# A change to a kernel

A Trainium2 kernel in raw Bass. Each change is traced through the code before it is run; then its result is given, and at the end why.

## The inputs

From the reference program:

~~~python
kernel_name = 'mk_xattn_ffn_d4_seqx_r8_a59b2f'
~~~

The reference program's inputs, by name, type and shape:

~~~text
x: float32 [32, 128, 128]
ctx_1024: float32 [32, 128, 128]
L0_xattn_Wg: float32 [128, 8]
L0_xattn_bg: float32 [8]
L0_xattn_W1: float32 [8, 128, 512]
L0_xattn_b1: float32 [8, 512]
L0_xattn_W2: float32 [8, 512, 128]
L0_xattn_b2: float32 [8, 128]
L0_ffn_centroids: float32 [8, 128]
L0_ffn_routing_bias: float32 [8]
L0_ffn_Wfc_r: float32 [8, 512, 128]
L0_ffn_Wproj_r: float32 [8, 128, 512]
L0_ffn_Wfc_sh: float32 [2, 512, 128]
L0_ffn_Wproj_sh: float32 [2, 128, 512]
L1_xattn_Wq: float32 [128, 128]
L1_xattn_bq: float32 [128]
L1_xattn_Wk: float32 [128, 128]
L1_xattn_bk: float32 [128]
L1_xattn_Wv: float32 [128, 128]
L1_xattn_bv: float32 [128]
L1_xattn_Wo: float32 [128, 128]
L1_xattn_bo: float32 [128]
L1_ffn_gate_w: float32 [8, 128]
L1_ffn_fc1_w: float32 [8, 512, 128]
L1_ffn_fc1_b: float32 [8, 1, 512]
L1_ffn_fc2_w: float32 [8, 512, 128]
L1_ffn_fc2_b: float32 [8, 1, 128]
L2_xattn_w_concat: float32 [128, 128]
L2_ffn_weight: float32 [128, 128]
L2_ffn_bias: float32 [128]
L3_xattn_Wq: float32 [16, 128, 8]
L3_xattn_Wk: float32 [16, 128, 8]
L3_xattn_Wv: float32 [16, 128, 8]
L3_xattn_Wo: float32 [128, 128]
L3_ffn_router_w: float32 [32, 128]
L3_ffn_router_bias: float32 [32]
L3_ffn_gate_w: float32 [32, 128, 128]
L3_ffn_up_w: float32 [32, 128, 128]
L3_ffn_down_w: float32 [32, 128, 128]
L3_ffn_sgate_w: float32 [512, 128]
L3_ffn_sup_w: float32 [512, 128]
L3_ffn_sdown_w: float32 [128, 512]
~~~

## The kernel

This version passes the check below. Parts that the changes do not touch are left out, as marked.

~~~python
from contextlib import ExitStack
import numpy as np
import concourse.bass as bass
from concourse import mybir
F32 = mybir.dt.float32
F32R = mybir.dt.float32r
BF16 = mybir.dt.bfloat16
F16 = mybir.dt.float16
FP8 = mybir.dt.float8e4
U32 = mybir.dt.uint32
ALU = mybir.AluOpType
ACT = mybir.ActivationFunctionType
AX = mybir.AxisListType
D = 128
TILES = 32
N = TILES * D
CH = 512
CHUNKS = N // CH
TPC = CH // D
PAIRS = CHUNKS // 2
EPS = 1e-5
EP = 40
MAXE = 36
# ... lines 24 to 30 stand in the diff
        self.sem, self.base, self.per, self.slots = sem, base, per, slots
        self.credit = per * slots
    def done(self, i):
        return i * self.per + (self.base + self.per * (1 + self.slots))
    def free(self, i):
        return i * self.per + (self.base + self.per)
class Chain:
    def __init__(self, sem):
        self.sem, self.count = sem, 0
    def __call__(self, eng, instruction):
        self.count += 1
        instruction.then_inc(self.sem, 1)
        eng.wait_ge(self.sem, self.count)
class Core:
    def __init__(self, nc, ctx):
        self.nc, self.ctx, self.counters, self.chains = nc, ctx, {}, {}
        self.passed = ctx.enter_context(nc.semaphore("s_passed"))
    def sb(self, name, shape, dt=F32, ctx=None):
        return (ctx or self.ctx).enter_context(self.nc.sbuf_tensor(name, shape, dt))
    def ps(self, name, ctx, shape=(128, CH), dt=F32):
        return ctx.enter_context(self.nc.psum_tensor(name, list(shape), dt))
    def counter(self, name, items, per=1, slots=2):
        if name not in self.counters:
            self.counters[name] = [self.ctx.enter_context(self.nc.semaphore(f"s_{name}")), 0]
        sem, base = self.counters[name]
        self.counters[name][1] += (items + slots) * per
        return Counter(sem, base, per, slots)
    def chain(self, name):
        if name not in self.chains:
            self.chains[name] = Chain(self.ctx.enter_context(self.nc.semaphore(f"s_{name}")))
        return self.chains[name]
def cols(i, n=CH):
    return bass.ds(i * n, n)
def mm3(pe, out, ah, al, bh, bl, start=True, stop=True):
    pe.matmul(out, ah, bh, start=start, stop=False)
    pe.matmul(out, ah, bl, start=False, stop=False)
# ... lines 67 to 72 stand in the diff
        stage = k.sb("ctx_stage", [128, 2, CH], F32, here)
        wr = k.sb("router_w", [D, 8], F32, here)
        br = k.sb("router_b", [128, 8], F32, here)
        ps = [k.ps(f"ps_logit{u}", here) for u in range(2)]
        loaded = k.counter("loaded", 4, 16)
# ... lines 78 to 82 left out
        made = k.chain("constants")
        block = here.enter_context(nc.Block())
        @block.sync
        def _(sp):
            sp.nop().then_inc(loaded.sem, loaded.credit)
            for a in arrived:
                sp.nop().then_inc(a.sem, a.credit)
            sp.dma_start(wr[:], router_w).then_inc(loaded.sem, 16)
            sp.dma_start(br[:], router_b.partition_broadcast(128)).then_inc(loaded.sem, 16)
            with sp.Fori(0, PAIRS) as it:
                for u in range(2):
                    c = it * 2 + u
                    sp.wait_ge(low.sem, low.free(c))
                    sp.sem_inc(k.passed, 1)
                    sp.wait_ge(scored.sem, scored.free(c))
                    sp.sem_inc(k.passed, 1)
                    sp.dma_start(stage[:, u], ctxT[:, cols(c)]).then_inc(arrived[u].sem, 16)
            sp.dma_start(k.X[:, :N // 2], x[:, :N // 2]).then_inc(loaded.sem, 16)
            sp.dma_start(k.X[:, N // 2:], x[:, N // 2:]).then_inc(loaded.sem, 16)
            sp.wait_ge(loaded.sem, loaded.done(3))
        @block.gpsimd
        def _(pool):
            made(pool, pool.memset(k.ident[:], 0.0))
# ... lines 106 to 116 stand in the diff
                dve.nop().then_inc(s.sem, s.credit)
            dve.wait_ge(loaded.sem, loaded.done(1))
            with dve.Fori(0, PAIRS) as it:
                for u in range(2):
                    c = it * 2 + u
                    dve.wait_ge(arrived[u].sem, arrived[u].done(it))
                    hi, lo = (k.context[:, cols(c, TPC), part, :] for part in range(2))
# ... lines 124 to 128 left out
                    dve.tensor_tensor(
                        logits[:, cols(c, TPC * 8)].rearrange("p (t e) -> p t e", e=8),
                        ps[u][:, :TPC * 8].rearrange("p (t e) -> p t e", e=8),
                        br[:].unsqueeze(1).to_broadcast([128, TPC, 8]), ALU.add).then_inc(kept.sem, 1)
        @block.tensor
        def _(pe):
            pe.nop().then_inc(scored.sem, scored.credit)
            pe.wait_ge(loaded.sem, loaded.done(1))
            with pe.Fori(0, PAIRS) as it:
                for u in range(2):
                    c = it * 2 + u
                    pe.wait_ge(arrived[u].sem, arrived[u].done(it))
                    pe.wait_ge(kept.sem, kept.free(c))
                    for t in range(TPC):
# ... lines 143 to 149 stand in the diff
        bst = k.sb(f"{name}_bst", [128, 2, TPC, 6], F32, here)
        agg = k.sb(f"{name}_agg", [128, 2, TPC, 2], F32, here)
        mv = k.sb(f"{name}_mv", [128, TILES * 2], F32, here)
        var = k.sb(f"{name}_var", [128, TILES], F32, here)
        std = k.sb(f"{name}_std", [128, TILES], F32, here)
        rstd = k.sb(f"{name}_rstd", [128, TILES], F32, here)
# ... lines 156 to 181 left out
        if router:
            wr_dram, br_dram, E, logits = router
# ... lines 184 to 196 left out
        loaded = k.counter("loaded", n_loads, 16) if n_loads else None
        block = here.enter_context(nc.Block())
        if n_loads:
            @block.sync
            def _(sp):
                sp.nop().then_inc(loaded.sem, loaded.credit)
                if router:
                    sp.dma_start(wr[:], wr_dram).then_inc(loaded.sem, 16)
                    if br_dram is not None:
                        sp.dma_start(br[:], br_dram.partition_broadcast(128)).then_inc(loaded.sem, 16)
                if quant:
                    sp.dma_start(wf[:], w_dram).then_inc(loaded.sem, 16)
                    sp.dma_start(bq[:], b_dram).then_inc(loaded.sem, 16)
                sp.wait_ge(loaded.sem, loaded.done(n_loads - 1))
        @block.scalar
        def _(act):
# ... lines 213 to 238 left out
        def _(pe):
# ... lines 240 to 250 left out
            if n_loads:
                pe.wait_ge(loaded.sem, loaded.done(n_loads - 1))
            if quant:
                pe.wait_ge(wquant.sem, wquant.done(0))
            with pe.Fori(0, PAIRS) as it:
# ... lines 256 to 262 left out
                for u in range(2):
                    c = it * 2 + u
                    if router:
                        pe.wait_ge(taken.sem, taken.done(c))
                        pe.wait_ge(kept.sem, kept.free(c))
                        for t in range(TPC):
                            last = pe.matmul(psl[u][:, E * t:E * t + E], xs[:, u, D * t:D * t + D], wr[:],
                                             start=True, stop=True, skip_group_check=True)
                        last.then_inc(scored.sem, 1)
                    if quant:
# ... lines 273 to 278 stand in the diff
                pool.nop().then_inc(xn_added.sem, xn_added.credit)
                with pool.Fori(0, PAIRS) as it:
                    for u in range(2):
                        c = it * 2 + u
                        pool.wait_ge(normed.sem, normed.done(c))
                        pool.tensor_tensor(k.X[:, cols(c)], k.X[:, cols(c)],
                                                        xn[:, u].rearrange("p t d -> p (t d)"), ALU.add) \
                                                            .then_inc(xn_added.sem, 1)
        @block.vector
        def _(dve):
            for s in (added, stats, merged, kept_mv, var_eps, inverted, normed, high, low, kept, wquant):
                dve.nop().then_inc(s.sem, s.credit)
            if n_loads:
                dve.wait_ge(loaded.sem, loaded.done(n_loads - 1))
# ... lines 293 to 369 left out
def finish_phase(k, out):
    nc = k.nc
    with ExitStack() as here:
# ... lines 373 to 378 left out
        block = here.enter_context(nc.Block())
        @block.scalar
        def _(act):
            act.nop().then_inc(staged.sem, staged.credit)
            with act.Fori(0, PAIRS) as it:
                for u in range(2):
                    c = it * 2 + u
                    act.wait_ge(returned.sem, returned.free(c))
                    act.sem_inc(k.passed, 1)
                    act.activation(ystage[:, u], k.Y[:, cols(c)], ACT.Copy).then_inc(staged.sem, 1)
        @block.tensor
        def _(pe):
            pe.nop().then_inc(returned.sem, returned.credit)
            with pe.Fori(0, PAIRS) as it:
                for u in range(2):
                    c = it * 2 + u
                    pe.wait_ge(staged.sem, staged.done(c))
                    pe.wait_ge(added.sem, added.free(c))
                    for t in range(TPC):
                        last = pe.transpose(psa[u][:, D * t:D * t + D], ystage[:, u, D * t:D * t + D], k.ident[:])
                    last.then_inc(returned.sem, 1)
        @block.vector
        def _(dve):
            dve.nop().then_inc(added.sem, added.credit)
            with dve.Fori(0, PAIRS) as it:
                for u in range(2):
                    c = it * 2 + u
                    dve.wait_ge(returned.sem, returned.done(c))
                    dve.tensor_tensor(k.X[:, cols(c)], k.X[:, cols(c)], psa[u][:], ALU.add).then_inc(added.sem, 1)
        @block.sync
        def _(sp):
            sp.nop().then_inc(stored.sem, stored.credit)
            with sp.Fori(0, PAIRS) as it:
                for u in range(2):
                    c = it * 2 + u
                    sp.wait_ge(added.sem, added.done(c))
                    sp.sem_inc(k.passed, 1)
                    sp.dma_start(out[:, cols(c)], k.X[:, cols(c)]).then_inc(stored.sem, 16)
            sp.wait_ge(stored.sem, stored.done(CHUNKS - 1))
def route_phase(k, name, E, top, logits, rule, shared=0, bias=None, cap=None):
    nc = k.nc
    W = TILES * E
    with ExitStack() as here:
# ... lines 422 to 430 left out
        psc = [k.ps(f"{name}_psc{u}", here, (128, CH), BF16) for u in range(2)]
        br = k.sb(f"{name}_br", [128, E], F32, here) if bias is not None else None
        loaded = k.counter("loaded", 1, 16) if bias is not None else None
# ... lines 434 to 452 left out
        block = here.enter_context(nc.Block())
# ... lines 454 to 456 left out
        def _(sp):
            if bias is not None:
                sp.nop().then_inc(loaded.sem, loaded.credit)
                sp.dma_start(br[:], bias.partition_broadcast(128)).then_inc(loaded.sem, 16)
                sp.wait_ge(loaded.sem, loaded.done(0))
        @block.gpsimd
        def _(pool):
            pool.nop().then_inc(ready.sem, ready.credit)
            for e in range(E):
                last = pool.memset(rev[:, e:e + 1], float(E - e))
            const(pool, last)
            if cap is not None:
                const(pool, pool.memset(ones[:], 1.0))
                const(pool, pool.affine_select(out=before[:], in_=ones[:], compare_op=ALU.is_gt, fill=0.0,
                                               base=0, pattern=[[1, 128]], channel_multiplier=-1))
            const(pool, pool.memset(parts[:], 0.0))
            if shared:
                const(pool, pool.memset(parts[:, :, 0, E:E + shared], 1.0))
            pool.nop().then_inc(ready.sem, 1)
        @block.scalar
        def _(act):
# ... lines 478 to 498 left out
        def _(pe):
            for s in (pturned, counted):
                pe.nop().then_inc(s.sem, s.credit)
            if cap is not None:
                pe.wait_ge(ready.sem, ready.done(0))
                pe.wait_ge(masks_ready.sem, masks_ready.done(0))
                pe.matmul(ps_in[:, :top * W], before[:], bits[:], start=True, stop=True)
                pe.matmul(ps_all[:, :top * W], ones[:], bits[:], start=True, stop=True).then_inc(counted.sem, 1)
            with pe.Fori(0, PAIRS) as it:
                for u in range(2):
                    c = it * 2 + u
                    pe.wait_ge(pstaged.sem, pstaged.done(c))
                    pe.wait_ge(pkept.sem, pkept.free(c))
                    for t in range(TPC):
                        last = pe.transpose(psc[u][:3 * EP, D * t:D * t + D], pstage[:, u, t], k.identb[:])
                    last.then_inc(pturned.sem, 1)
        @block.vector
        def _(dve):
# ... lines 517 to 560 left out
            if cap is not None:
# ... lines 562 to 565 left out
                src, dst, s = total[0], total[1], E
                while s < top * W:
                    link(dve, dve.tensor_copy(dst[:, :s], src[:, :s]))
                    link(dve, dve.tensor_tensor(dst[:, s:], src[:, s:], src[:, :top * W - s], ALU.add))
                    src, dst, s = dst, src, 2 * s
# ... lines 571 to 589 left out
def moe_phase(k, name, E, kind, w_dram, b1_dram=None, b2_dram=None):
# ... lines 591 to 595 left out
    Q = WC // 4
    HB = CH if glu else 2 * CH
# ... lines 598 to 602 left out
    with ExitStack() as here:
# ... lines 604 to 614 left out
        psc = [k.ps(f"{name}_psc{u}", here) for u in range(2)]
# ... lines 616 to 618 left out
        loaded = k.counter("loaded", 2 if b1_dram is not None else 0, 16)
# ... lines 620 to 633 left out
        block = here.enter_context(nc.Block())
        def sweep(eng, step):
            with eng.Fori(0, half - 1) as i:
                for j in range(STEPS):
                    step(i, j, False)
            for j in range(STEPS):
                step(half - 1, j, True)
# ... lines 641 to 645 left out
        def _(sp):
            sp.nop().then_inc(loaded.sem, loaded.credit)
            for a in arrived:
                sp.nop().then_inc(a.sem, a.credit)
            if b1_dram is not None:
                sp.dma_start(b1[:], b1_dram).then_inc(loaded.sem, 16)
                sp.dma_start(b2[:], b2_dram).then_inc(loaded.sem, 16)
            with sp.Fori(0, half) as i:
                for v in range(2):
                    sp.wait_ge(wsplit.sem, wsplit.free(i * 8 + (4 * v + 3)))
                    sp.sem_inc(k.passed, 1)
                    sp.dma_start(raw[:, v], w_dram[:, bass.ds(i * (2 * WC) + v * WC, WC)]) \
                        .then_inc(arrived[v].sem, 16)
        @block.gpsimd
        def _(pool):
# ... lines 661 to 664 left out
            def split(i, v, q):
                n = i * 8 + (4 * v + q)
                part = slice(q * Q, q * Q + Q)
# ... lines 668 to 675 left out
            def step(i, j, last):
# ... lines 677 to 689 left out
                pool.tensor_tensor(k.Y[:, c * CH:c * CH + CH], k.Y[:, c * CH:c * CH + CH], yt[:, j % 2],
                                              ALU.add).then_inc(summed.sem, 1)
            sweep(pool, step)
        @block.tensor
        def _(pe):
            for s in (first, second, bcast):
                pe.nop().then_inc(s.sem, s.credit)
            def up(i, j):
# ... lines 698 to 702 left out
                for p in range(PER):
# ... lines 704 to 708 left out
                    for f in range(2):
                        w = slice((2 * p + f) * D, (2 * p + f) * D + D)
                        last = mm3(pe, bank[:, f * CH:f * CH + CH], wh[:, v, w], wl[:, v, w], xh, xl)
                    last.then_inc(first.sem, 1)
            def down(i, j):
# ... lines 714 to 720 stand in the diff
                    pe.wait_ge(hsplit.sem, hsplit.done(i * (PER * STEPS) + (PER * j + p)))
                    for f in range(2 if PER == 2 else 1):
                        n = 2 * p + f
                        w = slice(W1 + n * D, W1 + n * D + D)
                        h = slice(n * CH, n * CH + CH)
# ... lines 726 to 738 left out
        def _(act):
            for s in (shared, gated) + ((hhigh,) if glu else (hidden,)):
                act.nop().then_inc(s.sem, s.credit)
            if b1_dram is not None:
                act.wait_ge(loaded.sem, loaded.done(1))
# ... lines 744 to 784 left out
        def _(dve):
# ... lines 786 to 789 left out
            def front(i, j):
# ... lines 791 to 797 left out
                for p in range(PER):
                    n = i * (PER * STEPS) + (PER * j + p)
                    part = slice(p * HB, p * HB + HB)
# ... lines 801 to 811 left out
            def weigh(i, j):
# ... lines 813 to 816 left out
                if b1_dram is not None:
                    dve.scalar_tensor_tensor(yt[:, j % 2], psy[j % 2][:],
                                                         b2[:, bass.ds(i * 2 + j // CHUNKS, 1)], share[:, j % 2],
                                                         ALU.add, ALU.mult).then_inc(weighed.sem, 1)
# ... lines 821 to 835 left out
def attention_phase(k, name, kind, w_q=None, w_k=None, w_v=None, w_o=None, b_q=None, b_k=None, b_v=None, b_o=None,
                    ctx_tok=None):
    nc = k.nc
    stable = kind == "stablemax"
    project = w_q is not None
    scale = float(np.float32(1.0) / np.float32(np.sqrt(np.float32(HD))))
    BPC = TPC
    BODY = 2 * BPC
    NB = GROUPS if stable else 2
    with ExitStack() as here:
# ... lines 846 to 852 stand in the diff
        ost = k.sb(f"{name}_ost", [128, 2, D], F32, here)
        ot = k.sb(f"{name}_ot", [128, 2, D], F32, here)
        wo = k.sb(f"{name}_wo", [D, D], F32, here)
        prob = k.Y[:].rearrange("p (s g c) -> p s g c", s=2, g=GROUPS)
        expd = k.scratch[:].rearrange("p (g c) -> p g c", g=GROUPS)
        if project:
            wraw = k.Y[:, :3 * D]
            wh = k.sb(f"{name}_wh", [D, 3 * D], F32R, here)
            wl = k.sb(f"{name}_wl", [D, 3 * D], F32R, here)
# ... lines 862 to 868 stand in the diff
        pst = [] if stable else [k.ps(f"{name}_pst{g}", here) for g in range(2)]
        pso = [k.ps(f"{name}_pso{u}", here) for u in range(2)]
        psm = k.ps(f"{name}_psm", here)
        psr = k.ps(f"{name}_psr", here)
        n_loads = (5 if stable else 1) + (3 if project else 0)
        loaded = k.counter("loaded", n_loads, 16)
        masked = [k.counter(f"masked{s}", CHUNKS, 16 * HEADS, slots=1) for s in range(2)]
        stat_in = [k.counter(f"stat_in{u}", CHUNKS // 2 * (not project), 16, slots=1) for u in range(2)]
# ... lines 877 to 883 stand in the diff
        mov_ready = k.counter("mov_ready", CHUNKS * project, slots=1)
        stat_ready = k.counter("stat_ready", CHUNKS * project)
        v_taken = k.counter("v_taken", CHUNKS * (not project), slots=1)
        score = k.counter("score", GROUPS * TILES, slots=32)
        curve = k.counter("curve", GROUPS * TILES)
        shift = k.counter("shift", GROUPS * TILES)
        exped = k.counter("exped", GROUPS * TILES)
# ... lines 891 to 896 stand in the diff
        otaken = k.counter("otaken", TILES)
        oproj = k.counter("oproj", TILES)
# ... lines 899 to 909 stand in the diff
                        chunk_piece(i, 1 + j // BPC, j % BPC)
                    item(i, j, not (last and j == BODY - 1))
            with eng.Fori(0, CHUNKS // 2 - 1) as i:
                body(i, False)
            body(CHUNKS // 2 - 1, True)
        def chunk(i, u):
            return i * 2 + u
        def batch(i, j):
            return i * BODY + j
# ... lines 919 to 921 left out
        def _(sp):
            for s in [loaded, v_in] + stat_in + masked:
                sp.nop().then_inc(s.sem, s.credit)
            if project:
                for n, w in enumerate((w_q, w_k, w_v)):
                    sp.dma_start(wraw[:, n * D:n * D + D], w).then_inc(loaded.sem, 16)
# ... lines 928 to 936 stand in the diff
                    if project:
                        sp.wait_ge(mov_ready.sem, mov_ready.done(c))
                        sp.sem_inc(k.passed, 1)
                        src = mov
                    else:
                        sp.wait_ge(score.sem, score.free(i * (2 * GROUPS * BPC) + (u * GROUPS * BPC + 15)))
                        sp.sem_inc(k.passed, 1)
                        sp.dma_start(stat[:, u].bitcast(F32), k.xn[:, :, cols(c)].bitcast(F32)) \
                            .then_inc(stat_in[u].sem, 16)
                        sp.wait_ge(v_taken.sem, v_taken.free(c))
                        sp.sem_inc(k.passed, 1)
                        sp.dma_start(vtmp[:], ctx_tok[:, cols(c)]).then_inc(v_in.sem, 16)
                        src = None
                    for half in range(2):
                        sp.wait_ge(score.sem, score.free(i * (4 * 8) + ((2 * u + half) * 8 + 23)))
                        sp.sem_inc(k.passed, 1)
                        for h in range(HEADS):
# ... lines 954 to 958 left out
                            sp.dma_start(ring[rows, half, :, :, h, :].rearrange("p b s q -> p (b s) q").bitcast(F32),
                                         rows_in.rearrange("p b s q -> p (b s) q").bitcast(F32)
                                         ).then_inc(masked[half].sem, 16)
        @block.gpsimd
# ... lines 963 to 983 stand in the diff
                if not project:
                    return
                c = chunk(i, u)
                n = i * 8 + (4 * u + q)
                pe.wait_ge(piece_out.sem, piece_out.free(n))
                if q == 3:
                    pe.wait_ge(piece_out.sem, piece_out.done(i * 8 + (4 * u + 2)))
                    for t in range(TPC):
                        last = pe.transpose(psm[:, D * t:D * t + D], vtmp[:, D * t:D * t + D], k.ident[:])
                    last.then_inc(pieces.sem, 1)
# ... lines 994 to 1000 left out
                mm3(pe, psm[:], wh[:, w], wl[:, w], xh, xl).then_inc(pieces.sem, 1)
            def scores(i, j, g):
                u, b, half = (j // BPC) % 2, j % BPC, (j // 2) % 2
                if g == 0:
                    if project:
                        pe.wait_ge(stat_ready.sem, stat_ready.done(i * 2 + j // BPC))
                    else:
                        pe.wait_ge(stat_in[u].sem, stat_in[u].done(i + j // BODY))
                    pe.wait_ge(masked[half].sem, masked[half].done(i * 2 + j // BPC))
                pe.wait_ge((probs if stable else shift).sem, (probs if stable else shift).free(group(i, j, g)))
                a = slice(b * D, b * D + D)
                m = ring[:, half, b % 2, :, 4 * g:4 * g + 4, :].rearrange("p l h q -> p l (h q)")
                mm3(pe, pss[g % NB][:], stat[:, u, 0, a], stat[:, u, 1, a], m[:, 0], m[:, 1]).then_inc(score.sem, 1)
            def tpose(i, j, g):
                n = group(i, j, g)
                pe.wait_ge(exped.sem, exped.done(n))
                pe.wait_ge(probs.sem, probs.free(n))
                for h in range(4):
# ... lines 1019 to 1041 stand in the diff
                pe.matmul(psr[:, D:2 * D], ot[:, j % 2], wo[:], start=True, stop=True,
                                    skip_group_check=True).then_inc(oproj.sem, 1)
            def item(i, j, more):
                for g in range(GROUPS):
                    if more:
                        scores(i, j + 1, g)
# ... lines 1048 to 1066 stand in the diff
                act.wait_ge(loaded.sem, loaded.done(n_loads - 1))
            def chunk_piece(i, u, q):
                if q != 2 or not project:
                    return
                n = i * 8 + (4 * u + q)
                act.wait_ge(pieces.sem, pieces.done(n))
                act.wait_ge(piece_out.sem, piece_out.free(n))
                if stable:
                    act.activation(vtmp[:], psm[:], ACT.Identity, bias=bias[:, 2:3]).then_inc(piece_out.sem, 1)
                else:
                    act.activation(vtmp[:], psm[:], ACT.Copy).then_inc(piece_out.sem, 1)
            def scores(i, j, g):
                n = group(i, j, g)
                act.wait_ge(shift.sem, shift.done(n))
                if stable:
                    act.wait_ge(probs.sem, probs.free(i * (BODY * GROUPS) + (j * GROUPS + g + 2)))
                    act.activation(expd[:, g % 2], rot[:, g % 2], ACT.Ln, bias=1.0).then_inc(curve.sem, 1)
                    act.wait_ge(curve.sem, curve.done(n))
                    act.activation(expd[:, g % 2], expd[:, g % 2], ACT.Exp, scale=-1.0).then_inc(exped.sem, 1)
# ... lines 1086 to 1106 stand in the diff
        def _(dve):
# ... lines 1108 to 1136 stand in the diff
                    return
                dve.wait_ge(pieces.sem, pieces.done(n))
                if q == 0:
# ... lines 1140 to 1142 left out
                else:
                    dve.wait_ge(score.sem, score.free(i * (2 * GROUPS * BPC) + (u * GROUPS * BPC + 15)))
                    hi, lo = (stat[:, u % 2, part].rearrange("p (t q) -> p t q", q=D) for part in range(2))
                    ready = stat_ready
                src = psm[:]
                if stable:
# ... lines 1149 to 1152 left out
                    dve.tensor_scalar(ptmp, psm[:], bias[:, q:q + 1], scale if q == 0 else 1.0,
                                                    ALU.add, ALU.mult).then_inc(piece_out.sem, 1)
                    dve.wait_ge(piece_out.sem, piece_out.done(n))
                    src = ptmp
                src = src.rearrange("p (t q) -> p t q", q=D)
                m = i * 4 + (2 * u + q)
                dve.tensor_copy(hi, src).then_inc(tmp_high.sem, 1)
                dve.wait_ge(tmp_high.sem, tmp_high.done(m))
                dve.tensor_tensor(lo, src, hi.bitcast(F32), ALU.subtract).then_inc(ready.sem, 1)
                if not stable:
                    dve.wait_ge(ready.sem, ready.done(c))
                    dve.nop().then_inc(piece_out.sem, 1)
            def front(i, j, g):
                n = group(i, j, g)
                dve.wait_ge(score.sem, score.done(n))
                if stable:
                    dve.wait_ge(curve.sem, curve.free(n))
# ... lines 1170 to 1173 left out
                dve.tensor_reduce(mx[:, g % 2], s3, AX.X, ALU.max).then_inc(curve.sem, 1)
                dve.wait_ge(curve.sem, curve.done(n))
                dve.wait_ge(exped.sem, exped.free(n))
                dve.tensor_tensor(rot[:, g % 2].rearrange("p (h q) -> p h q", h=4), s3,
                                            spread(mx[:, g % 2], D), ALU.subtract).then_inc(shift.sem, 1)
            def back(i, j, g):
                dve.wait_ge(exped.sem, exped.done(group(i, j, g)))
                dve.wait_ge(values.sem, values.free(i * BODY + (j + 6)))
                dve.scalar_tensor_tensor(prob[:, j % 2, g], pss[g][:], 0.0, expd[:, g % 2],
                                                   ALU.max, ALU.add).then_inc(probs.sem, 1)
            def scores(i, j, g):
                front(i, j, g)
                if stable and g > 0:
                    back(i, j, g - 1)
                if stable and g == GROUPS - 1:
# ... lines 1189 to 1196 stand in the diff
                dve.wait_ge(oturned.sem, oturned.free(n))
                dve.tensor_tensor(ost[:, j % 2].rearrange("p (h d) -> p h d", d=HD), o[:, :, :HD],
                                            spread(rs[:, j % 2], HD), ALU.mult).then_inc(onorm.sem, 1)
            def add(i, j):
                n = batch(i, j)
                dve.wait_ge(oproj.sem, oproj.done(n))
                dve.tensor_tensor(k.X[:, cols(n, D)], k.X[:, cols(n, D)], psr[:, D:2 * D], ALU.add) \
# ... lines 1204 to 1217 stand in the diff
        k.X = k.sb("X", [128, N])
        k.Y = k.sb("Y", [128, N])
        k.xn = k.sb("xn", [128, 2, N], F32R)
# ... lines 1221 to 1241 stand in the diff
        attention_phase(k, "a2", "softmax", w_o=a["L2x_Wo"], ctx_tok=a["ctx_tok"])
# ... lines 1243 to 1249 stand in the diff
def _lay_out(v):
    v = {n: np.asarray(a) for n, a in v.items()}
    def tokens(x):
        return x.reshape(TILES, D, D).transpose(1, 0, 2).reshape(D, N)
# ... lines 1254 to 1303 left out
~~~

## The check

Each version is built for the chip and then run in the instruction-level simulator with its race detector on. The run must end, and the outputs must be finite and agree with the reference within bounds. A version can fail by a data race, a semaphore race, a deadlock, NaN or inf, wrong values, a read of memory that it has not written, or a refusal by the build. The simulator fills memory that was never written with NaN and refuses most reads of bytes that still belong to an earlier tile. The race detector takes semaphore waits and drains, with what follows from them, as order. Queue order serves between TensorE's matmuls and transposes, except in the row-tile case below; on another engine it does not order a compute instruction's write after an earlier compute instruction's read, whatever the distance. It also counts as data races, when nothing orders them, two engines on one PSUM bank and 32-partition quadrant, reads included; two matmuls from different row tiles of one tiling mode into one bank and quadrant; and two Pool instructions in which different Q7 cores both read or both write the same 16 partitions, the cores being counted from each operand's start partition. A wait on an engine's compute instruction covers its earlier compute instructions. Most reads of SBUF or PSUM bytes last written under another tensor's name are refused, padding included.

## Change 1, to the kernel above

~~~diff
--- before.py
+++ after.py
@@ -24,7 +24,8 @@
 HEADS = 16
 HD = D // HEADS
 GROUPS = HEADS // 4
-HV = HD + 1
+OCT = 8
+HR = D // OCT
 BIG = 1e30
 class Counter:
     def __init__(self, sem, base, per, slots):
@@ -67,6 +68,13 @@
     return pe.matmul(out, al, bh, start=False, stop=stop)
 def spread(ap, n):
     return ap.unsqueeze(2).to_broadcast([ap.shape[0], ap.shape[1], n])
+def make_select(k, pool):
+    made = k.chain("constants")
+    sel = k.select[:3 * EP].rearrange("p (e m) -> p e m", m=D)
+    made(pool, pool.memset(k.select[:], 0.0))
+    for part in range(3):
+        made(pool, pool.affine_select(out=sel, in_=sel, compare_op=ALU.not_equal, fill=1.0,
+                                      base=-EP * part, pattern=[[-1, MAXE], [0, D]], channel_multiplier=1))
 def setup_phase(k, x, ctxT, router_w, router_b, logits):
     nc = k.nc
     with ExitStack() as here:
@@ -106,11 +114,6 @@
             made(pool, pool.affine_select(out=k.ident[:], in_=k.ident[:], compare_op=ALU.not_equal, fill=1.0,
                                           base=0, pattern=[[-1, D]], channel_multiplier=1))
             made(pool, pool.tensor_copy(k.identb[:], k.ident[:]))
-            made(pool, pool.memset(k.select[:], 0.0))
-            sel = k.select[:].rearrange("p (e m) -> p e m", m=D)
-            for part in range(3):
-                made(pool, pool.affine_select(out=sel, in_=sel, compare_op=ALU.not_equal, fill=1.0,
-                                              base=-EP * part, pattern=[[-1, MAXE], [0, D]], channel_multiplier=1))
         @block.vector
         def _(dve):
             for s in (high, low, kept):
@@ -143,7 +146,7 @@
                         last = pe.matmul(ps[u][:, 8 * t:8 * t + 8], stage[:, u, D * t:D * t + D], wr[:],
                                          start=True, stop=True, skip_group_check=True)
                     last.then_inc(scored.sem, 1)
-def norm_phase(k, name, add_y=False, add_xn=False, router=None, quant=None):
+def norm_phase(k, name, add_y=False, add_xn=False, router=None, quant=None, new_select=False):
     nc = k.nc
     with ExitStack() as here:
         ystage = k.sb(f"{name}_ystage", [128, 2, CH], F32, here)
@@ -273,6 +276,10 @@
                         pe.wait_ge(low.sem, low.done(c))
                         pe.wait_ge(rounded.sem, rounded.free(c))
                         pe.matmul(psl[u][:], wq[:], x16[:, u], start=True, stop=True).then_inc(scored.sem, 1)
+        if new_select:
+            @block.gpsimd
+            def _(pool):
+                make_select(k, pool)
         if add_xn:
             @block.gpsimd
             def _(pool):
@@ -714,7 +721,7 @@
                 c, v = j % CHUNKS, j // CHUNKS
                 t = i * STEPS + j
                 pe.wait_ge(shared.sem, shared.free(t))
-                pe.matmul(psc[j % 2][:], k.select[:, bass.ds(i * (2 * D) + v * D, D)],
+                pe.matmul(psc[j % 2][:], k.select[:3 * EP, bass.ds(i * (2 * D) + v * D, D)],
                                     k.combT[:, c * CH:c * CH + CH], start=True, stop=True).then_inc(bcast.sem, 1)
                 pe.wait_ge(weighed.sem, weighed.free(t))
                 for p in range(PER):
@@ -846,7 +853,9 @@
         stat = k.sb(f"{name}_stat", [128, 2, 2, CH], F32R, here)
         mov = k.sb(f"{name}_mov", [128, BPC, 2, D], F32R, here) if project else None
         ring = k.sb(f"{name}_ring", [128, 2, 2, 2, HEADS, D], F32R, here)
-        vx = k.sb(f"{name}_vx", [128, 2, BPC, HEADS, HV], F32, here)
+        vx = k.sb(f"{name}_vx", [128, 2, BPC, HEADS * HD], F32, here)
+        vpad = k.select[:].bitcast(F32).rearrange("p (o h w) -> p o h w", o=2, h=OCT)
+        oraw = k.sb(f"{name}_oraw", [128, 2, 2 * D], F32, here)
         vtmp = k.sb(f"{name}_vtmp", [128, CH], F32, here)
         rot = k.sb(f"{name}_rot", [128, 2, CH], F32, here)
         rs = k.sb(f"{name}_rs", [128, 2, HEADS], F32, here)
@@ -862,7 +871,7 @@
         if stable:
             ptmp = k.scratch[:, 2 * CH:3 * CH]
             bias = k.sb(f"{name}_bias", [128, 3], F32, here)
-            bo = k.sb(f"{name}_bo", [128, D], F32, here)
+            bo = k.scratch[:, 3 * CH:3 * CH + D]
         else:
             mx = k.sb(f"{name}_mx", [128, 2, 4], F32, here)
         pss = [k.ps(f"{name}_pss{g}", here) for g in range(NB)]
@@ -877,7 +886,8 @@
         v_in = k.counter("v_in", CHUNKS * (not project), 16, slots=1)
         wh_done = k.counter("proj_w_high", int(project))
         wl_done = k.counter("proj_w_low", int(project))
-        zeroed = k.counter("zeroed", 2)
+        zeroed = k.counter("zeroed", 3)
+        half_zeroed = k.counter("half_zeroed", 1)
         pieces = k.counter("piece_product", 4 * CHUNKS * project, slots=1)
         piece_out = k.counter("piece_taken", 4 * CHUNKS * project, slots=1)
         tmp_high = k.counter("piece_high", 2 * CHUNKS * project, slots=1)
@@ -891,6 +901,10 @@
         tposed = k.counter("tposed", GROUPS * TILES * (not stable), slots=4)
         probs = k.counter("probs", GROUPS * TILES, slots=NB)
         values = k.counter("values", TILES, slots=8)
+        padded = k.counter("padded", 2 * TILES, slots=16)
+        octets = k.counter("octets", TILES, slots=1)
+        rawtaken = k.counter("rawtaken", TILES)
+        rawturned = k.counter("rawturned", TILES)
         inverse = k.counter("inverse", TILES)
         onorm = k.counter("onorm", TILES)
         oturned = k.counter("oturned", TILES)
@@ -899,11 +913,13 @@
         xadded = k.counter("xadded", TILES, slots=1)
         bo_added = k.counter("bo_added", int(stable))
         block = here.enter_context(nc.Block())
-        def sweep(eng, chunk_piece, scores, item):
+        def sweep(eng, chunk_piece, scores, item, after_first=None):
             for q in range(4):
                 chunk_piece(0, 0, q)
             for g in range(GROUPS):
                 scores(0, 0, g)
+            if after_first:
+                after_first()
             def body(i, last):
                 for j in range(BODY):
                     if not (last and j >= BPC):
@@ -928,9 +944,10 @@
             if stable:
                 for n, b in enumerate((b_q, b_k, b_v)):
                     sp.dma_start(bias[:, n:n + 1], b).then_inc(loaded.sem, 16)
-                sp.dma_start(bo[:], b_o.partition_broadcast(128)).then_inc(loaded.sem, 16)
+                sp.dma_start(bo, b_o.partition_broadcast(128)).then_inc(loaded.sem, 16)
             sp.dma_start(wo[:], w_o).then_inc(loaded.sem, 16)
-            sp.wait_ge(zeroed.sem, zeroed.done(0))
+            sp.wait_ge(zeroed.sem, zeroed.done(2))
+            sp.wait_ge(half_zeroed.sem, half_zeroed.done(0))
             with sp.Fori(0, CHUNKS // 2) as i:
                 for u in range(2):
                     c = chunk(i, u)
@@ -963,21 +980,43 @@
         def _(pool):
             pool.nop().then_inc(zeroed.sem, zeroed.credit)
             pool.nop().then_inc(bo_added.sem, bo_added.credit)
-            pool.memset(ring[:].rearrange("p s b l h q -> p (s b l h q)").bitcast(F32), 0.0).then_inc(zeroed.sem, 1)
-            pool.memset(vx[:].rearrange("p s b h v -> p (s b h v)"), 1.0).then_inc(zeroed.sem, 1)
+            pool.nop().then_inc(padded.sem, padded.credit)
+            pool.memset(vpad.rearrange("p o h w -> p (o h w)"), 0.0).then_inc(zeroed.sem, 1)
+            pool.wait_ge(zeroed.sem, zeroed.done(0))
+            pool.memset(vpad[:, :, :, HD:HD + 1], 1.0).then_inc(zeroed.sem, 1)
+            pool.memset(ring[:, 0].rearrange("p b l h q -> p (b l h q)").bitcast(F32), 0.0).then_inc(zeroed.sem, 1)
+            pool.wait_ge(zeroed.sem, zeroed.done(2))
             if stable:
                 pool.wait_ge(loaded.sem, loaded.done(n_loads - 1))
                 pool.tensor_tensor(k.X[:].rearrange("p (t d) -> p t d", d=D),
                                                 k.X[:].rearrange("p (t d) -> p t d", d=D),
-                                                bo[:].unsqueeze(1).to_broadcast([128, TILES, D]), ALU.add) \
+                                                bo.unsqueeze(1).to_broadcast([128, TILES, D]), ALU.add) \
                                                     .then_inc(bo_added.sem, 1)
+            with pool.Fori(0, CHUNKS // 2) as i:
+                for j in range(BODY):
+                    u, b = j // BPC, j % BPC
+                    if b == 0:
+                        if project:
+                            pool.wait_ge(piece_out.sem, piece_out.done(i * 8 + (4 * u + 3)))
+                        else:
+                            pool.wait_ge(v_taken.sem, v_taken.done(chunk(i, u)))
+                    for o in range(2):
+                        if o == 0:
+                            pool.wait_ge(octets.sem, octets.free(i * BODY + j))
+                        else:
+                            pool.wait_ge(values.sem, values.free(i * BODY + (j + 7)))
+                        pool.sem_inc(k.passed, 1)
+                        pool.tensor_copy(vpad[:, o, :, 0:HD],
+                                                    vx[:, u, b, o * OCT * HD:(o + 1) * OCT * HD]
+                                                    .rearrange("p (h d) -> p h d", h=OCT)).then_inc(padded.sem, 1)
         order = (0, 1) if stable else (1, 0)
         @block.tensor
         def _(pe):
-            for s in (pieces, score, tposed, values, oturned, oproj):
+            for s in (pieces, score, tposed, octets, values, rawturned, oturned, oproj):
                 pe.nop().then_inc(s.sem, s.credit)
             pe.wait_ge(loaded.sem, loaded.done(n_loads - 1))
-            pe.wait_ge(zeroed.sem, zeroed.done(1))
+            pe.wait_ge(zeroed.sem, zeroed.done(2))
+            pe.wait_ge(half_zeroed.sem, half_zeroed.done(0))
             if project:
                 pe.wait_ge(wl_done.sem, wl_done.done(0))
             def chunk_piece(i, u, q):
@@ -1019,23 +1058,29 @@
                     last = pe.transpose(pst[g % 2][:, D * h:D * h + D], expd[:, g, D * h:D * h + D], k.ident[:])
                 last.then_inc(tposed.sem, 1)
             def times_v(i, j, g):
-                u, b = j // BPC, j % BPC
                 n = batch(i, j)
+                if g % 2 == 0:
+                    pe.wait_ge(padded.sem, padded.done(i * (2 * BODY) + (2 * j + g // 2)))
                 if g == 0:
-                    if project:
-                        pe.wait_ge(piece_out.sem, piece_out.done(i * 8 + (4 * u + 3)))
-                    else:
-                        pe.wait_ge(v_taken.sem, v_taken.done(chunk(i, u)))
-                    pe.wait_ge(onorm.sem, onorm.free(n))
+                    pe.wait_ge(rawtaken.sem, rawtaken.free(n))
                 pe.wait_ge(probs.sem, probs.done(group(i, j, g)))
                 for h in range(4 * g, 4 * g + 4):
-                    last = pe.matmul(pso[j % 2][:, HV * h:HV * h + HV], prob[:, j % 2, g, D * (h % 4):D * (h % 4) + D],
-                                     vx[:, u, b, h], start=True, stop=True, skip_group_check=True)
+                    o, r = h // OCT, h % OCT
+                    window = vpad[:, o].rearrange("p h w -> p (h w)")[:, D * r:D * r + D]
+                    last = pe.matmul(pso[j % 2][:, D * o:D * o + D], window,
+                                     prob[:, j % 2, g, D * (h % 4):D * (h % 4) + D], start=r == 0, stop=r == OCT - 1)
+                if g == 1:
+                    last.then_inc(octets.sem, 1)
                 if g == GROUPS - 1:
                     last.then_inc(values.sem, 1)
+            def turn_raw(i, j):
+                pe.wait_ge(rawtaken.sem, rawtaken.done(batch(i, j)))
+                pe.wait_ge(xadded.sem, xadded.free(batch(i, j)))
+                for o in range(2):
+                    last = pe.transpose(psr[:, 2 * D + D * o:3 * D + D * o], oraw[:, j % 2, D * o:D * o + D], k.ident[:])
+                last.then_inc(rawturned.sem, 1)
             def turn(i, j):
                 pe.wait_ge(onorm.sem, onorm.done(batch(i, j)))
-                pe.wait_ge(xadded.sem, xadded.free(batch(i, j)))
                 pe.transpose(psr[:, :D], ost[:, j % 2], k.ident[:]).then_inc(oturned.sem, 1)
             def out(i, j):
                 pe.wait_ge(otaken.sem, otaken.done(batch(i, j)))
@@ -1048,19 +1093,22 @@
                     if not stable:
                         tpose(i, j, g)
                     if g == 0 and j > 0:
+                        turn_raw(i, j - 1)
+                    if g == 2 and j > 0:
                         turn(i, j - 1)
                     if g > 0:
                         times_v(i, j, g - 1)
-                    if g == 2 and j > 0:
+                    if g == 3 and j > 0:
                         out(i, j - 1)
                 times_v(i, j, GROUPS - 1)
                 if j == BODY - 1:
+                    turn_raw(i, j)
                     turn(i, j)
                     out(i, j)
             sweep(pe, chunk_piece, scores, item)
         @block.scalar
         def _(act):
-            for s in (exped, otaken) + ((curve,) if stable else (probs,)):
+            for s in (exped, rawtaken, otaken) + ((curve,) if stable else (probs,)):
                 act.nop().then_inc(s.sem, s.credit)
             if stable:
                 nc.scalar.preload_act_table_set("natural_log_exp_and_others")
@@ -1086,21 +1134,28 @@
                 else:
                     act.wait_ge(tposed.sem, tposed.free(n))
                     act.activation(expd[:, g], rot[:, g % 2], ACT.Exp, scale=scale).then_inc(exped.sem, 1)
+            def take_raw(i, j):
+                act.wait_ge(values.sem, values.done(batch(i, j)))
+                act.wait_ge(rawturned.sem, rawturned.free(batch(i, j)))
+                act.activation(oraw[:, j % 2], pso[j % 2][:, :2 * D], ACT.Copy).then_inc(rawtaken.sem, 1)
             def take(i, j):
                 act.wait_ge(oturned.sem, oturned.done(batch(i, j)))
                 act.wait_ge(oproj.sem, oproj.free(batch(i, j)))
                 act.activation(ot[:, j % 2], psr[:, :D], ACT.Copy).then_inc(otaken.sem, 1)
             def item(i, j, more):
                 for g in range(GROUPS):
+                    if g == 0 and j > 0:
+                        take_raw(i, j - 1)
                     if not stable:
                         act.wait_ge(tposed.sem, tposed.done(group(i, j, g)))
                         act.wait_ge(values.sem, values.free(i * BODY + (j + 6)))
                         act.activation(prob[:, j % 2, g], pst[g % 2][:], ACT.Copy).then_inc(probs.sem, 1)
-                    if g == 1 and j > 0:
+                    if g == 3 and j > 0:
                         take(i, j - 1)
                     if more:
                         scores(i, j + 1, g)
                 if j == BODY - 1:
+                    take_raw(i, j)
                     take(i, j)
             sweep(act, chunk_piece, scores, item)
         @block.vector
@@ -1108,29 +1163,29 @@
             for s in (wh_done, wl_done, piece_out, tmp_high, mov_ready, stat_ready, v_taken, shift, inverse,
                       onorm, xadded) + ((probs,) if stable else (curve,)):
                 dve.nop().then_inc(s.sem, s.credit)
+            dve.nop().then_inc(half_zeroed.sem, half_zeroed.credit)
+            dve.memset(ring[:, 1].rearrange("p b l h q -> p (b l h q)").bitcast(F32), 0.0) \
+                .then_inc(half_zeroed.sem, 1)
             dve.wait_ge(loaded.sem, loaded.done(n_loads - 1))
-            dve.wait_ge(zeroed.sem, zeroed.done(1))
             if project:
                 dve.tensor_copy(wh[:], wraw).then_inc(wh_done.sem, 1)
                 dve.wait_ge(wh_done.sem, wh_done.done(0))
                 dve.tensor_tensor(wl[:], wraw, wh[:].bitcast(F32), ALU.subtract).then_inc(wl_done.sem, 1)
                 dve.wait_ge(wl_done.sem, wl_done.done(0))
-            if stable:
-                dve.wait_ge(bo_added.sem, bo_added.done(0))
             def chunk_piece(i, u, q):
                 c = chunk(i, u)
                 n = i * 8 + (4 * u + q)
                 if q == 2:
                     return
                 if q == 3:
-                    dve.wait_ge(values.sem, values.free(i * (2 * BPC) + (u * BPC + 3)))
+                    dve.wait_ge(padded.sem, padded.free(i * (4 * BPC) + (2 * u * BPC + 7)))
                     if project:
                         dve.wait_ge(pieces.sem, pieces.done(n))
                         src = psm[:]
                     else:
                         dve.wait_ge(v_in.sem, v_in.done(c))
                         src = vtmp[:]
-                    ins = dve.tensor_copy(vx[:, u % 2, :, :, 0:HD], src.rearrange("p (b h d) -> p b h d", b=BPC, h=HEADS))
+                    ins = dve.tensor_copy(vx[:, u % 2], src.rearrange("p (b d) -> p b d", b=BPC))
                     ins.then_inc((piece_out if project else v_taken).sem, 1)
                     return
                 if not project:
@@ -1189,8 +1244,8 @@
                     back(i, j, g)
             def normalise(i, j):
                 n = batch(i, j)
-                dve.wait_ge(values.sem, values.done(n))
-                o = pso[j % 2][:, :HEADS * HV].rearrange("p (h v) -> p h v", v=HV)
+                dve.wait_ge(rawturned.sem, rawturned.done(n))
+                o = psr[:, 2 * D:].rearrange("p (h v) -> p h v", v=HR)
                 dve.wait_ge(onorm.sem, onorm.free(n))
                 dve.reciprocal(rs[:, j % 2], o[:, :, HD]).then_inc(inverse.sem, 1)
                 dve.wait_ge(inverse.sem, inverse.done(n))
@@ -1204,14 +1259,19 @@
                     .then_inc(xadded.sem, 1)
             def item(i, j, more):
                 for g in range(GROUPS):
+                    if more:
+                        scores(i, j + 1, g)
+                    if g == 1 and j > 0:
+                        normalise(i, j - 1)
                     if g == 3 and j > 0:
                         add(i, j - 1)
-                    if more:
-                        scores(i, j + 1, g)
-                normalise(i, j)
                 if j == BODY - 1:
+                    normalise(i, j)
                     add(i, j)
-            sweep(dve, chunk_piece, scores, item)
+            def after_first():
+                if stable:
+                    dve.wait_ge(bo_added.sem, bo_added.done(0))
+            sweep(dve, chunk_piece, scores, item, after_first)
 def network(nc, a, out):
     with ExitStack() as ctx:
         k = Core(nc, ctx)
@@ -1221,21 +1281,21 @@
         k.context = k.sb("context", [128, TILES, 2, D], F32R)
         k.scratch = k.sb("scratch", [128, N // 2])
         k.combT = k.scratch[:].bitcast(BF16)[:3 * EP, :]
-        k.select = k.sb("select", [3 * EP, MAXE * D], BF16)
+        k.select = k.sb("select", [128, MAXE * D], BF16)
         k.ident = k.sb("ident", [D, D])
         k.identb = k.sb("identb", [D, D], BF16)
         def logits(E):
             return k.scratch[:, :TILES * E]
         setup_phase(k, a["x"], a["ctxT"], a["L0x_Wg"], a["L0x_bg"], logits(8))
         route_phase(k, "r0", 8, 2, logits(8), "logits")
-        norm_phase(k, "n0")
+        norm_phase(k, "n0", new_select=True)
         moe_phase(k, "m0", 8, "relu", a["L0x_w"], a["L0x_b1"], a["L0x_b2"])
         norm_phase(k, "n1", add_y=True, add_xn=True, router=(a["L0f_cT"], None, 8, logits(8)))
         route_phase(k, "r1", 8, 2, logits(8), "sigmoid", shared=2, bias=a["L0f_rb"])
         moe_phase(k, "m1", 10, "gelu", a["L0f_w"])
         norm_phase(k, "n2", add_y=True)
         attention_phase(k, "a1", "stablemax", *(a[f"L1x_W{w}"] for w in "qkvo"), *(a[f"L1x_b{w}"] for w in "qkvo"))
-        norm_phase(k, "n3", router=(a["L1f_gT"], None, 8, logits(8)))
+        norm_phase(k, "n3", router=(a["L1f_gT"], None, 8, logits(8)), new_select=True)
         route_phase(k, "r3", 8, 2, logits(8), "softmax", cap=2 * N // 8)
         moe_phase(k, "m3", 8, "relu", a["L1f_w"], a["L1f_b1"], a["L1f_b2"])
         norm_phase(k, "n4", add_y=True)
@@ -1243,7 +1303,7 @@
         norm_phase(k, "n5", quant=(a["L2f_wT"], a["L2f_b"]))
         norm_phase(k, "n6", add_y=True)
         attention_phase(k, "a3", "softmax", *(a[f"L3x_W{w}"] for w in "qkvo"))
-        norm_phase(k, "n7", router=(a["L3f_rT"], a["L3f_rb"], 32, logits(32)))
+        norm_phase(k, "n7", router=(a["L3f_rT"], a["L3f_rb"], 32, logits(32)), new_select=True)
         route_phase(k, "r7", 32, 4, logits(32), "softmax", shared=4)
         moe_phase(k, "m7", 36, "swiglu", a["L3f_w"])
         finish_phase(k, out)
~~~

### Trace

1. Hunks in order.
- `HV` goes; `OCT = 8`, `HR = 16`.
- `make_select` is new, leaves setup, and is called on Pool in norms n0, n3, n7.
- The MoE broadcast matmul reads `k.select[:3 * EP]`; `select` grows to 128 partitions.
- Attention buffers: `vx` becomes [128,2,4,128], `vpad` aliases `k.select`, `oraw` is new, `bo` moves to `k.scratch[:, 1536:1664]`.
- Counters: `zeroed` has 3 items; `half_zeroed`, `padded`, `octets`, `rawtaken`, `rawturned` are new.
- Pool zeroes `vpad` and `ring[:, 0]`, then copies `vx` into `vpad` per batch. DVE zeroes `ring[:, 1]`.
- PE `times_v` swaps operands and accumulates 8 heads into `pso[:, D*o:]`. `turn_raw` writes `psr[:, 256:512]`.
- ACT gains `take_raw`; `take` moves to g == 3.
- DVE `normalise` reads `psr` and runs one batch late; the `bo_added` wait moves to `after_first`.

2. Counter arithmetic, relative to base: the start value is `slots`, `done(i)` is i+1+slots, and `free(i)` is i+1. So `free(i)` means item i−slots is done.

3. Layout. `select` holds 4608 bf16, or 2304 fp32, so o=2, h=8, w=144. Head r has values at 144r..144r+7 and the ones column at 144r+8. Window r is [128r, 128r+128). Head r lands at offset 16r, its sum at 16r+8. Head r−1 ends at 144r−136, below 128r for r ≤ 7. Head r+1 starts at 144r+144, beyond 128r+128. Window 7 ends at 1024 ≤ 1152. After `turn_raw`, 256 columns split into 16 heads of `HR = 16`, with the sum at `o[:, :, HD]`. The layout agrees.

4. Accumulation. Octet 0 (g = 0, 1) finishes in columns 0..127 before octet 1 starts with `start=True` in columns 128..255. The Trainium skill, "PSUM — Partial Sum Buffer", states that a first matmul clears bits over the bank, not data, so octet 0 keeps its values. In `psr`, `turn` and `out` each overwrite with their own first matmul.

5. `select` rebuilds. The printed order is n0, m0, n1, m1, a1, n3, m3, a2, a3, n7, m7. Each MoE after an attention has a rebuild before it. n0, n3 and n7 have no `add_xn`, so there is one Pool section each. Every step in `make_select` is chained by `made`. All accesses use the name `select`.

6. `vpad` reuse.
- `octets.free(n)` with slots 1 means batch n−1's octet-0 matmuls are done.
- `values.free(n+7)` with slots 8 means values item n−1 is done.
- PE waits `padded.done(2n + g//2)`.
- The ones memset follows `zeroed.done(0)`, and the copies follow `zeroed.done(2)`.

Both halves are ordered in both directions.

7. `vx` reuse. For chunk c the wait index is 8c+7, and with slots 16 it means item 8c−9, the last copy of chunk c−2, which used the same slot. The call with u = 2 gives 16i+23 = 8(2i+2)+7, consistent.

8. `pso` and `oraw`. PE waits `rawtaken.free(n)`, meaning `take_raw(n−2)` on the same bank is done. ACT waits `values.done(n)` and `rawturned.free(n)`. DVE no longer touches `pso`. These close.

9. `bo` and the moved wait. `expd[:, g % 2]` uses columns 0..1023, `ptmp` 1024..1535 and `bo` 1536..1663, all disjoint. `add` follows `after_first`, so `k.X` stays ordered. The dropped DVE wait on `zeroed` guarded the old ones in `vx`, which are gone.

10. The `psr` bank now has five users: `turn_raw`, `turn` and `out` on PE, `take` on ACT, and `normalise` and `add` on DVE. All cover 128 partitions of one bank. For batch m:
- `turn_raw(m)` waits `xadded.free(m)`, so `add(m−1)` is done, and through `oproj` and `otaken` so is `take(m−1)`.
- `normalise(m)` waits `rawturned.done(m)`, which also covers `out(m−1)` as an earlier PE instruction.
- `turn(m)` waits `onorm.done(m)`, set by the last `psr` read; the reciprocal is covered by `inverse.done`.
- `take(m)` waits `oturned.done(m)`, `out(m)` waits `otaken.done(m)`, and `add(m)` waits `oproj.done(m)`.

This is one chain per batch and across batches, so no two engines meet in the bank.

11. Deadlock, stable case (NB = 4), item j.
- PE order: scores(j+1,0), `turn_raw(j−1)`, scores 1, `times_v` 0, scores 2, `turn(j−1)`, `times_v` 1, scores 3, `out(j−1)`, `times_v` 2 and 3.
- ACT opens with `take_raw(j−1)`, which needs only PE's item j−1.
- DVE runs front 0, front 1, back(j+1,0), then `normalise(j−1)`. `back` waits `values.free(i*BODY + j+7)`, values item j−1, already done.
- DVE at g = 2 runs `back(j+1,1)` and front 2, which needs PE scores 2, issued before `turn`.
- ACT `take(j−1)` at g = 3 needs `turn`, which needs `normalise`, reached at g = 1.
- ACT issues `take` before its scores(j+1,3).
- DVE at g = 3 runs `back(i, j, g)` for g = 3, which waits `exped` of (j+1,3). ACT reaches that after `take` and `shift` 3; `shift` 3 needs PE scores 3, issued before `out`.
- `add(j−1)` then needs `out`, which needs `take`.

No cycle forms.

12. Deadlock, softmax case (NB = 2).
- `probs.free(n)` for `tpose(j,g)` needs ACT's copy of group n−2.
- ACT's copy 3 precedes `take(j−1)`. It needs `tpose(j,3)`, which PE issues before `out(j−1)`.
- PE scores(j+1,3) waits `shift.free`, shift (j+1,1), which DVE issues before `normalise`.
- DVE front(j+1,3) waits `exped.free`, exp (j+1,1), issued by ACT at g = 1.
- ACT exp (j+1,g) waits `tposed.free` with slots 4, that is `tpose(j,g)`.

Every wait is met by an earlier instruction of its producer.

13. Body ends and chunk pieces.
- At j = 7 the tail runs `take_raw`, `turn_raw`, `normalise`, `turn`, `take`, `out`, `add`, after `add(6)`.
- At j = 0 of the next trip these steps are skipped. In the last item `more` is false, and `normalise(6)` and `add(6)` still run.
- DVE's q = 3 piece at j = 3 for chunk 1 waits index 15, met by the credit.
- At j = 7 for chunk 2 it waits padded item 7, batch 3.
- Pool batch 4 needs piece 7, made by DVE at the start of item 3 from PE's piece there.

The totals match: `padded` 64, `octets` 32, `zeroed` 3.

14. Space and legality. Per partition, `vx` shrinks by 512 bytes, `oraw` adds 2048, and `bo` frees 512, for about 1 KiB of growth. `select` keeps 9216 bytes. The total is not formed here. Five semaphores are added. Pool operands are all in SBUF and start at partition 0, so each core stays on its own partitions. The `times_v` operands are both fp32, and no PSUM tensor is added.

15. Weighing. No fault was found in layout, ordering or progress. The riskiest new access is `turn_raw` writing `psr[:, 256:512]` in the bank that `add` and `take` read; `pe.wait_ge(xadded.sem, xadded.free(batch(i, j)))` closes it. The residual risk is the SBUF total. The version is expected to pass.

Verdict before the run: it passes the check (chance of passing: 80 in 100).

### Result

The version passed the check.

## Why change 1 passed

A near version failed with a data race:

~~~text
PsumBankConflict: PSUM bank conflict (core 0): PE WRITE(a1_psr) and the earlier DVE READ(a1_psr) both use PSUM bank 7, partitions 0-31, and nothing orders them: the earlier instruction is DVE instruction #1244 and engine PE is only synchronized with DVE instructions through #1241.
Prior Instruction I-9263 : DVE TensorTensor out=[dt.float32@X_set:R[DVE_tmp_9268][[4096, 128], [1, 128]]] in=[dt.float32@X_set:R[DVE_tmp_9268][[4096, 128], [1, 128]], dt.float32@a1_psr_set+128:[[512, 128], [1, 128]]] op=AluOpType.add  update:S[s_xadded]++1
[cut]
~~~

From that version to this one:

~~~diff
--- before.py
+++ after.py
@@ -1076,5 +1076,5 @@
             def turn_raw(i, j):
                 pe.wait_ge(rawtaken.sem, rawtaken.done(batch(i, j)))
-                pe.wait_ge(onorm.sem, onorm.free(i * BODY + (j + 1)))
+                pe.wait_ge(xadded.sem, xadded.free(batch(i, j)))
                 for o in range(2):
                     last = pe.transpose(psr[:, 2 * D + D * o:3 * D + D * o], oraw[:, j % 2, D * o:D * o + D], k.ident[:])
@@ -1082,5 +1082,4 @@
             def turn(i, j):
                 pe.wait_ge(onorm.sem, onorm.done(batch(i, j)))
-                pe.wait_ge(xadded.sem, xadded.free(batch(i, j)))
                 pe.transpose(psr[:, :D], ost[:, j % 2], k.ident[:]).then_inc(oturned.sem, 1)
             def out(i, j):
~~~

The tightest place is the `psr` bank. The change adds `turn_raw`, whose transposes write columns 256..511, while DVE's `add` reads `psr[:, D:2 * D]`, columns 128..255. The deciding rule is in the message and in the Trainium skill, "PSUM — Partial Sum Buffer", which agree: two engines on one bank and quadrant collide, even on disjoint columns.

The line that keeps it right is `pe.wait_ge(xadded.sem, xadded.free(batch(i, j)))` in `turn_raw`. With `slots=1`, `free(m)` means `add(m−1)` is done.

The near version waited there on `onorm.free(i * BODY + (j + 1))`. With two slots that covers only `normalise(m−1)`, which DVE issues at g == 1, before `add(m−1)` at g == 3. The message names that add: I-9263 reads `a1_psr_set+128` and increments `s_xadded`, DVE #1244, with PE synchronized only through #1241. The PE instruction is cut from the message; it is likely the first `turn_raw` transpose.

Before the change the `xadded` wait stood in `turn`, then the first PE write to `psr` per batch. The near version left it there, behind `turn_raw` in PE order. Dropping it from `turn` is safe, since PE has already passed the same wait in `turn_raw`. A chip run: not run.

The trace in hindsight. Step 10 decided it, chaining every `psr` access and closing `turn_raw` with `xadded.free(m)`; step 15 named that line.

Step 10's "five users" is false: there are six, `turn_raw`, `turn`, `out`, `take`, `normalise` and `add`.

Step 14's "about 1 KiB of growth" holds only for the stable phase (2048 − 512 − 512 = 1024 bytes). `bo` exists only under `if stable`, so the softmax phases grow by 1536 bytes.

Step 11's PE order is false near its end: at g == 3 `item` runs scores 3, then `times_v` 2, then `out(j−1)`, and `times_v` 3 comes after the loop. The progress argument does not depend on it, since scores 3 still precedes `out`.

Steps 11 and 12 rested on left-out lines: the definition of `group`, and for step 11 the stable `shift` increment. The result settles the SBUF total left open in step 14 and the progress argument, in the simulator.

To carry over. When a change adds a PE write into a PSUM bank that other engines already read, check that the wait on the previous batch's last reader stands before the new first write, even where the columns are disjoint.
